# A change to a kernel

A Trainium2 kernel in Tile. Each change is traced through the code before it is run; then its result is given, and at the end why.

## The kernel

This version passes the check below.

~~~python
from contextlib import ExitStack
import numpy as np
import concourse.bass as bass
import concourse.tile as tile
from concourse import mybir
from concourse._compat import with_exitstack
FP = mybir.dt.float32
AF = mybir.ActivationFunctionType
ALU = mybir.AluOpType
AX = mybir.AxisListType
PSUM = bass.MemoryType.PSUM
G = 8
CPG = 8
C = G * CPG
CRED = C // 2
H = W = 56
N = H * W
CR = 7
CH = CR * W
NCH = N // CH
HALF = NCH // 2
QT = 128
NQ = N // QT
TAIL = N - NQ * QT
DW = 2 * W
BANK = 512
NROT = 6
EXT = CPG + NROT - 1
EPS = 1e-5
CONV3_SCALE = 0.1
STEPS = [
    (0, [0, 2, 4, 5]),
    (1, [0, 2, 4, 1]),
    (2, [0, 2, 4, 5]),
    (3, [0, 2, 4, 1]),
    (4, []),
]
NSLOT = 4
NRND = 5
NPROD = sum(1 + len(bs) for _, bs in STEPS)
PERM = np.array([(h * 4 + gl) * CPG + i for h in range(2) for i in range(CPG) for gl in range(4)])
COLS = ["b2", "beta2_0", "b3", "beta3_0", "gamma2", "beta2", "mean2", "var2"]
ROWS = ["beta2_0", "beta3_0", "gamma1", "beta1", "mean1", "var1"]
@with_exitstack
def tile_poly_conv_attention(
    ctx: ExitStack,
    tc: tile.TileContext,
    x: bass.AP,
    wpoly: bass.AP,
    wi: bass.AP,
    wd: bass.AP,
    cols: bass.AP,
    rows: bass.AP,
    out: bass.AP,
):
    nc = tc.nc
    B = out.shape[0]
    NP = B // 2
    IT = 2 * NQ + 1
    before = {}
    def pin(i):
        i = getattr(i, "ins", i)
        if i.engine in before:
            tc.add_manual_dep(
                i,
                before[i.engine],
                mybir.DependencyInfo(mybir.DependencyClass.NoSync, mybir.DependencyReason.DATA),
                reason="order",
            )
        before[i.engine] = i.name
    class Pinned:
        def __init__(self, eng):
            self.eng = eng
        def __getattr__(self, op):
            f = getattr(self.eng, op)
            def call(*args, **kw):
                i = f(*args, **kw)
                pin(i)
                return i
            return call
    pe, dve, act, pool, sync = map(Pinned, (nc.tensor, nc.vector, nc.scalar, nc.gpsimd, nc.sync))
    const = ctx.enter_context(tc.tile_pool(name="const", bufs=1))
    xp = ctx.enter_context(tc.tile_pool(name="xp", bufs=2))
    prp = ctx.enter_context(tc.tile_pool(name="prp", bufs=21))
    yp = ctx.enter_context(tc.tile_pool(name="yp", bufs=1))
    thp = ctx.enter_context(tc.tile_pool(name="thp", bufs=1))
    gp = ctx.enter_context(tc.tile_pool(name="gp", bufs=2))
    ep = ctx.enter_context(tc.tile_pool(name="ep", bufs=4))
    rp = ctx.enter_context(tc.tile_pool(name="rp", bufs=1))
    sp = ctx.enter_context(tc.tile_pool(name="sp", bufs=5))
    ps = ctx.enter_context(tc.tile_pool(name="ps", bufs=1, space=PSUM))
    pa = ctx.enter_context(tc.tile_pool(name="pa", bufs=1, space=PSUM))
    wq = const.tile([128, NRND, 2, 32], FP, name="wq")
    w4 = const.tile([128, 128], FP, name="w4")
    at = 0
    for s, (_, bs) in enumerate(STEPS):
        for h in range(2) if s < NSLOT else ():
            act.dma_start(
                out=wq[s::NSLOT, :, h, :],
                in_=wpoly[h * 32 : h * 32 + 32, at : at + NRND, h * 32 : h * 32 + 32],
            )
        if s == NSLOT:
            act.dma_start(out=w4, in_=wpoly[:, at, :])
        at += 1 + len(bs)
    colt = const.tile([128, len(COLS)], FP, name="colt")
    wdt = const.tile([128, 9], FP, name="wdt")
    wit = const.tile([128, C], FP, name="wit")
    rowt = const.tile([128, len(ROWS), C], FP, name="rowt")
    act.dma_start(out=rowt, in_=rows.partition_broadcast(128))
    for half in (0, C):
        act.dma_start(out=colt[half : half + C, :], in_=cols)
        act.dma_start(out=wdt[half : half + C, :], in_=wd)
        act.dma_start(out=wit[half : half + C, :], in_=wi)
    tpad = const.tile([128, H + 2, W + 2], FP, name="tpad")
    pool.memset(tpad, 0.0)
    NJ = N // DW // 4
    oneh = const.tile([128, NJ, 32], FP, name="oneh")
    pool.memset(oneh, 0.0)
    pool.memset(oneh[:, :, NJ:], 1.0)
    for j in range(NJ):
        pool.memset(oneh[:, j, j : j + 1], 1.0)
    sel = const.tile([128, NJ, C], FP, name="sel")
    ones = const.tile([128, C], FP, name="ones")
    pool.memset(ones, 1.0)
    pool.memset(sel, 0.0)
    for j in range(NJ):
        act.dma_start(out=sel[j::32, j, :], in_=ones[j::32, :])
    def col(name):
        return colt[:, COLS.index(name) : COLS.index(name) + 1]
    def row(name):
        return rowt[:, ROWS.index(name), :]
    def rsqrt_eps(name, var, n):
        v = const.tile([128, n], FP, name=f"v_{name}")
        dve.tensor_scalar(v, var, EPS, None, ALU.add)
        s = const.tile([128, n], FP, name=f"s_{name}")
        act.activation(s, v, AF.Sqrt)
        r = const.tile([128, n], FP, name=f"r_{name}")
        dve.reciprocal(r, s)
        h = const.tile([128, n], FP, name=f"h_{name}")
        dve.tensor_tensor(h, r, r, ALU.mult)
        dve.tensor_tensor(h, h, v, ALU.mult)
        dve.tensor_scalar(h, h, -0.5, 1.5, ALU.mult, ALU.add)
        dve.tensor_tensor(r, r, h, ALU.mult)
        return r
    b3row = const.tile([128, C], FP, name="b3row")
    dve.tensor_scalar(b3row, row("beta3_0"), CONV3_SCALE, None, ALU.mult)
    for k in range(NRND):
        by = row("beta2_0") if k == 0 else b3row
        w = wq[:, k, :, :].rearrange("p h o -> p (h o)")
        dve.tensor_tensor(w, w, by, ALU.mult)
    for half in (0, C):
        w = w4[:, half : half + C]
        dve.tensor_tensor(w, w, row("beta2_0"), ALU.mult)
    bias0 = const.tile([128, 1], FP, name="bias0")
    dve.tensor_tensor(bias0, col("b3"), col("beta3_0"), ALU.mult)
    dve.tensor_scalar(bias0, bias0, CONV3_SCALE, None, ALU.mult)
    t0 = const.tile([128, 1], FP, name="t0")
    dve.tensor_tensor(t0, col("b2"), col("beta2_0"), ALU.mult)
    dve.tensor_tensor(bias0, bias0, t0, ALU.add)
    s1 = rsqrt_eps("bn1", row("var1"), C)
    dve.tensor_tensor(s1, s1, row("gamma1"), ALU.mult)
    dve.tensor_tensor(wit, wit, s1, ALU.mult)
    bias1 = const.tile([128, C], FP, name="bias1")
    dve.tensor_tensor(bias1, row("mean1"), s1, ALU.mult)
    dve.tensor_tensor(bias1, row("beta1"), bias1, ALU.subtract)
    GQ = BANK // C
    bias1r = const.tile([128, GQ, C], FP, name="bias1r")
    for k in range(GQ):
        dve.tensor_copy(bias1r[:, k, :], bias1)
    s2 = rsqrt_eps("bn2", col("var2"), 1)
    dve.tensor_tensor(s2, s2, col("gamma2"), ALU.mult)
    dve.tensor_scalar(wdt, wdt, s2, W / H, ALU.mult, ALU.mult)
    bias2 = const.tile([128, 1], FP, name="bias2")
    dve.tensor_tensor(bias2, col("mean2"), s2, ALU.mult)
    dve.tensor_tensor(bias2, col("beta2"), bias2, ALU.subtract)
    yt = yp.tile([128, 2, N], FP, name="y")
    ys = [yt[:, p, :] for p in range(2)]
    prods = {}
    LOADS = {
        "0": [(0, 1, 0, 0)],
        "a": [(0, 1, 0, 1)],
        "2": [(0, 1, 2, 0)],
        "4": [(0, 1, 4, 0)],
        "b": [(0, 2, 5, 0), (1, 2, 1, 0)],
    }
    def products(n, c, ks, eng):
        prs = {}
        for k in ks:
            b, h = 2 * n + k // 2, k % 2
            xs = {}
            for name, lanes in LOADS.items():
                t = xp.tile([128, CH], FP, name=f"x{name}_{n}_{c}_{k}", tag=f"x{name}")
                for s0, every, d, grow in lanes:
                    src = bass.AP(
                        x.tensor,
                        ((b * 2 + h) * EXT + d) * 4 * N + c * CH,
                        [[N, 32], [grow * 4 * N, NSLOT // every], [1, CH]],
                    )
                    sync.dma_start(out=t[s0::every, :] if every > 1 else t, in_=src)
                xs[name] = t
            quad = prp.tile([128, CH], FP, name=f"p_{n}_{c}_{k}_0", tag="pr")
            eng.tensor_tensor(quad, xs["0"], xs["a"], ALU.mult)
            mine = [quad]
            for r, of in enumerate(("0", "2", "4", "b")):
                p = prp.tile([128, CH], FP, name=f"p_{n}_{c}_{k}_{r + 1}", tag="pr")
                eng.tensor_tensor(p, quad, xs[of], ALU.mult)
                mine.append(p)
            prs[k] = mine
        xc = xp.tile([128, CH], FP, name=f"xc_{n}_{c}_{ks[0]}", tag="xc")
        x4 = xp.tile([128, CH], FP, name=f"x4_{n}_{c}_{ks[0]}", tag="x4")
        for t, d in ((xc, 0), (x4, 4)):
            for k in ks:
                src = bass.AP(
                    x.tensor, ((4 * n + k) * EXT + d) * 4 * N + c * CH, [[N, 32], [1, CH]]
                )
                sync.dma_start(out=t[k * 32 : k * 32 + 32, :], in_=src)
        at = slice(ks[0] * 32, ks[-1] * 32 + 32)
        p4 = prp.tile([128, CH], FP, name=f"p4_{n}_{c}_{ks[0]}", tag="pr")
        eng.tensor_tensor(p4[at], xc[at], x4[at], ALU.mult)
        prods[n, c, ks] = prs, p4, xc
    def poly(n, c, ks):
        prs, p4, xc = prods.pop((n, c, ks))
        at = slice(ks[0] * 32, ks[-1] * 32 + 32)
        p = ps.tile([128, HALF, BANK], FP, name=f"py_{n}_{c}_{ks[0]}", tag="ps")
        for r in range(NRND + 1):
            for k in ks:
                pe.matmul(
                    out=p[k * 32 : k * 32 + 32, 0, :CH],
                    lhsT=wq[:, r, k % 2, :] if r < NRND else w4[at, k * 32 : k * 32 + 32],
                    rhs=prs[k][r] if r < NRND else p4[at],
                    start=(r == 0),
                    stop=(r == NRND),
                )
        dve.scalar_tensor_tensor(
            ys[n % 2][at, bass.ts(c, CH)], p[at, 0, :CH], bias0[at], xc[at], ALU.add, ALU.add
        )
    ths = {}
    gts = {}
    def load_theta(b):
        y = ys[b // 2 % 2]
        p0 = (b % 2) * C
        th = thp.tile([128, N], FP, name=f"th_{b}", tag=f"th{b % 2}")
        for r in range(4):
            sync.dma_start(out=th[r * 32 : r * 32 + 32, :], in_=y[p0 : p0 + CRED, :])
        ths[b] = th
    def g_step(n, k, images):
        y = ys[n % 2]
        shared = k == NQ // GQ
        p = ps.tile([128, HALF, BANK], FP, name=f"pg_{n}_{k}_{images[0]}", tag="ps")
        for j in images:
            if (n, j) not in gts:
                gts[n, j] = gp.tile([128, NQ, C], FP, name=f"g{j}_{n}", tag=f"g{j}", bufs=1 + j)
            if shared and (n, 2) not in gts:
                gts[n, 2] = gp.tile([128, C], FP, name=f"gx_{n}", tag="gx")
        for q in range(1 if shared else GQ):
            for j in images:
                k0 = (k * GQ + q) * QT
                o0, m = (j * C, TAIL) if shared else (0, QT)
                pe.matmul(
                    out=p[o0 : o0 + m, j, q * C : (q + 1) * C],
                    lhsT=y[j * C : j * C + C, k0 : k0 + m],
                    rhs=wit[j * C : j * C + C, :],
                    start=True,
                    stop=True,
                )
        dsts = []
        for j in images:
            if shared:
                at = slice(j * C, j * C + C)
                src, dst, by = p[at, j, :C], gts[n, 2][at, :], bias1[at, :]
            else:
                dst = gts[n, j][:, k * GQ : (k + 1) * GQ, :].rearrange("p q c -> p (q c)")
                src, by = p[:, j, :], bias1r.rearrange("p q c -> p (q c)")
            dve.tensor_tensor(dst, src, by, ALU.add)
            dsts.append(dst)
        for dst in dsts:
            dve.tensor_scalar(dst, dst, 0.0, 6.0, ALU.max, ALU.min)
    def tile_at(t):
        n, r = divmod(t, IT)
        return n, (0 if r < NQ else 2 if r == NQ else 1), r % (NQ + 1)
    es = {}
    stats = {}
    avs = {}
    def scores(t, half):
        n, kind, q = tile_at(t)
        if half == 0:
            es[t] = ep.tile([128, N], FP, name=f"e_{t}", tag="e")
            mx = sp.tile([128, 2], FP, name=f"mx_{t}", tag="mx")
            nm = sp.tile([128, 1], FP, name=f"nm_{t}", tag="nm")
            z = sp.tile([128, 1], FP, name=f"z_{t}", tag="z")
            rz = sp.tile([128, 1], FP, name=f"rz_{t}", tag="rz")
            stats[t] = mx, nm, z, rz
        p = ps.tile([128, HALF, BANK], FP, name=f"ps_{t}_{half}", tag="ps")
        for j in range(HALF):
            r = j * 32
            c = half * HALF + j
            for i in (0, 1) if kind == 2 else (kind,):
                th = ths[2 * n + i][r : r + CRED, :]
                o0, k0, m = (i * C, NQ * QT, TAIL) if kind == 2 else (0, q * QT, QT)
                pe.matmul(
                    out=p[o0 : o0 + m, j, :CH],
                    lhsT=th[:, k0 : k0 + m],
                    rhs=th[:, bass.ts(c, CH)],
                    start=True,
                    stop=True,
                )
        e = es[t][:, half * HALF * CH : (half + 1) * HALF * CH]
        dve.tensor_scalar(
            e.rearrange("p (j c) -> p j c", c=CH), p[:, :, :CH], 1.0, None, ALU.mult, ALU.max,
            accum_out=stats[t][0][:, half : half + 1],
        )
    def first_softmax(t):
        mx, nm, z, _ = stats[t]
        dve.tensor_reduce(nm, mx, AX.X, ALU.max, negate=True)
        act.activation(es[t], es[t], AF.Exp, bias=nm, scale=1.0, accum_out=z)
    def second_softmax(t):
        _, _, z, rz = stats.pop(t)
        dve.reciprocal(rz, z)
        act.activation(es[t], es[t], AF.Exp, scale=rz)
    def attend(t, b, part):
        n, kind, q = tile_at(t)
        e = es[t]
        rows_ = slice((b % 2) * C, (b % 2) * C + C) if kind == 2 else slice(0, 128)
        g = gts[n, kind][rows_, :] if kind == 2 else gts[n, kind][:, q, :]
        first = kind == b % 2 == 0 and q == 0 or kind == 2 and b % 2 == 1
        last = kind == 2 and b % 2 == 0 or kind == b % 2 == 1 and q == NQ - 1
        if first and part == 0:
            avs[b] = pa.tile([128, HALF, BANK], FP, name=f"av_{b}", tag="av")
        av = avs[b]
        for k in (0, 1, 2) if part == 0 else (3,):
            for j in range(4):
                c = 2 * k + j // 2
                pe.matmul(
                    out=av[j * 32 : j * 32 + 32, k, :CH],
                    lhsT=g[:, (j % 2) * 32 : (j % 2) * 32 + 32],
                    rhs=e[rows_, bass.ts(c, CH)],
                    start=first,
                    stop=last,
                    skip_group_check=True,
                )
        if part == 0:
            return
        for j in range(NJ):
            for s in range(4):
                pe.matmul(
                    out=av[s * 32 : s * 32 + 32, HALF - 1, CH : CH + DW],
                    lhsT=oneh[rows_, j, :],
                    rhs=e[rows_, bass.ts(NJ * s + j, DW)],
                    start=False,
                    stop=last and j == NJ - 1,
                    skip_group_check=True,
                )
    nums = {}
    def take(b):
        av = avs.pop(b)
        rd = rp.tile([128, DW], FP, name=f"rd_{b}", tag="rd")
        dve.reciprocal(rd, av[:, HALF - 1, CH : CH + DW])
        num = rp.tile([128, HALF, CH], FP, name=f"num_{b}", tag="num")
        dve.tensor_copy(num, av[:, :, :CH])
        nums[b] = rd, num
    def normalise(b):
        rd, num = nums.pop(b)
        o0 = (b % 2) * C
        pd = ps.tile([128, HALF, BANK], FP, name=f"pd_{b}", tag="ps")
        for j in range(NJ):
            r = 2 * j
            pieces = [(r, 2)] if r + 1 != CR else [(r, 1), (r + 1, 1)]
            for r, nr in pieces:
                hf, at, fr = r // CR, r % CR * W, (r - 2 * j) * W
                for k in range(HALF):
                    pe.matmul(
                        out=pd[hf * C : hf * C + C, k, at : at + nr * W],
                        lhsT=sel[k * 32 : k * 32 + 32, j, :],
                        rhs=rd[k * 32 : k * 32 + 32, fr : fr + nr * W],
                        start=True,
                        stop=True,
                    )
        for hf in range(2):
            at = slice(hf * C, hf * C + C)
            dst = tpad[o0 : o0 + C, 1 : 1 + H, 1 : 1 + W].rearrange(
                "p (k u r) w -> p u k r w", u=2, r=CR
            )[:, hf]
            dve.tensor_tensor(
                dst,
                num[at].rearrange("p k (r w) -> p k r w", w=W),
                pd[at, :, :CH].rearrange("p k (r w) -> p k r w", w=W),
                ALU.mult,
            )
    NB = 4
    BR = H // NB
    def conv_step(n, k):
        b, k = divmod(k, 9)
        y = ys[n % 2][:, bass.ts(b, BR * W)]
        yr = y.rearrange("p (r w) -> p r w", w=W)
        dy, dx = divmod(k, 3)
        if k == 0:
            dve.tensor_scalar(y, y, bias2, None, ALU.add)
        dve.scalar_tensor_tensor(
            yr,
            tpad[:, b * BR + dy : b * BR + dy + BR, dx : dx + W],
            wdt[:, k : k + 1],
            yr,
            ALU.mult,
            ALU.add,
        )
        if k == 8:
            sync.dma_start(
                out=out[2 * n : 2 * n + 2].rearrange("b c n -> (b c) n")[:, bass.ts(b, BR * W)],
                in_=y,
            )
    beside = {}
    def put(t, place, what):
        beside.setdefault((t, place), []).append(what)
    def run(t, place):
        for f in beside.pop((t, place), []):
            f()
    LAG = 3
    ALL = (0, 1, 2, 3)
    NG = NQ // GQ + 1
    last = NP * IT
    def put_poly(n, ks, steps, eng):
        for c, t in enumerate(steps):
            put(steps[c - 1] if c else t - 4, "loads", lambda c=c: products(n, c, ks, eng))
            put(t, "end", lambda c=c: poly(n, c, ks))
    for c in range(NCH):
        put(-1, "end", lambda c=c: products(0, c, (0, 1), dve))
        put(-1, "end", lambda c=c: poly(0, c, (0, 1)))
    put(-1, "end", lambda: load_theta(0))
    put(-1, "end", lambda: g_step(0, 0, (0,)))
    for k in range(1, NG):
        put(k, "end", lambda k=k: g_step(0, k, (0,)))
    for c in range(NCH):
        put(0 if c < 2 else 2 * c, "loads", lambda c=c: products(0, c, (2, 3), pool))
        put(2 * c + 3, "end", lambda c=c: poly(0, c, (2, 3)))
    put(18, "end", lambda: load_theta(1))
    for k in range(NG):
        put(18 + k, "end", lambda k=k: g_step(0, k, (1,)))
    for n in range(NP):
        base = n * IT
        if n:
            put(base + 2, "loads", lambda n=n: load_theta(2 * n + 1))
        for k in range(36):
            put(base + IT + LAG + 2 + k // 2, "gap", lambda n=n, k=k: conv_step(n, k))
        if n + 1 < NP:
            first, apart = (20, 3.7) if n == 0 else (10, 4.7)
            steps = [base + int(first + apart * c) for c in range(NCH)]
            put_poly(n + 1, ALL, steps, pool)
            put(steps[-1], "end", lambda n=n: load_theta(2 * n + 2))
            for k in range(NG):
                put(steps[-1] + 1 + k, "end", lambda n=n, k=k: g_step(n + 1, k, (0, 1)))
    run(-1, "end")
    pending = []
    t = 0
    while t < last + LAG or beside or pending:
        u = t - LAG
        new, old = t < last, 0 <= u < last
        todo = []
        if old:
            n, kind, q = tile_at(u)
            todo = [2 * n, 2 * n + 1] if kind == 2 else [2 * n + kind]
        run(t, "loads")
        if new:
            scores(t, 0)
        run(t, "gap")
        if old:
            attend(u, todo[0], 0)
        if new:
            scores(t, 1)
            first_softmax(t)
        if 0 <= t - 1 < last:
            second_softmax(t - 1)
        if old:
            attend(u, todo[0], 1)
        if pending:
            normalise(pending.pop())
        if old and (kind == 2 or kind == 1 and q == NQ - 1):
            take(todo[0])
            pending.append(todo[0])
        if len(todo) == 2:
            attend(u, todo[1], 0)
            attend(u, todo[1], 1)
        if old:
            del es[u]
        run(t, "end")
        t += 1
def _poly_weights(w2, w3):
    i2, j2 = np.triu_indices(CPG)
    at2 = {ij: k for k, ij in enumerate(zip(i2.tolist(), j2.tolist()))}
    t3 = [(i, j, k) for i in range(CPG) for j in range(i, CPG) for k in range(j, CPG)]
    at3 = {ijk: k for k, ijk in enumerate(t3)}
    wts = np.zeros((2, 2, CPG, 4, NPROD, 2, 2, CPG, 4), np.float32)
    seen = set()
    p = 0
    def place(w, at, p, offsets):
        for i in range(CPG):
            m = tuple(sorted((i + o) % CPG for o in offsets))
            if m in seen:
                continue
            seen.add(m)
            for img in range(2):
                for g in range(G):
                    h, gl = divmod(g, 4)
                    wts[img, h, i, gl, p, img, h, :, gl] = w[g, :, at[m]]
    for a, bs in STEPS:
        place(w2, at2, p, (0, a))
        for k, b in enumerate(bs):
            place(w3, at3, p + 1 + k, (0, a, b))
        p += 1 + len(bs)
    assert len(seen) == len(at2) + len(at3)
    return wts.reshape(128, NPROD, 128)
def kernel(**inputs):
    import concourse.bacc as _bacc
    from concourse.bass_utils import run_bass_kernel_spmd as _run
    a = {k: np.asarray(v) for k, v in inputs.items()}
    B = a["x"].shape[0]
    xg = a["x"].reshape(B, 2, 4, CPG, N).transpose(0, 1, 3, 2, 4)
    xg = np.concatenate([xg, xg[:, :, : EXT - CPG]], axis=2).reshape(B, 2, EXT * 4, N)
    vec = {
        "b2": a["L0_conv_b2"],
        "b3": a["L0_conv_b3"],
        "beta2_0": a["L0_conv_beta2"].reshape(C),
        "beta3_0": a["L0_conv_beta3"].reshape(C),
        **{k: a[f"L1_conv_{k}"] for k in ("gamma1", "beta1", "mean1", "var1")},
        **{k: a[f"L1_conv_{k}"] for k in ("gamma2", "beta2", "mean2", "var2")},
    }
    vec = {k: v[PERM] for k, v in vec.items()}
    arrays = {
        "x": xg,
        "wpoly": _poly_weights(a["L0_conv_W2"], a["L0_conv_W3"]),
        "wi": a["L1_conv_w_inside"].reshape(C, C)[PERM][:, PERM].T,
        "wd": a["L1_conv_w_dw"].reshape(C, 9)[PERM],
        "cols": np.stack([vec[k] for k in COLS], axis=1),
        "rows": np.stack([vec[k] for k in ROWS], axis=0),
    }
    arrays = {f"in_{k}_dram": np.ascontiguousarray(v) for k, v in arrays.items()}
    nc = _bacc.Bacc("TRN2", target_bir_lowering=False, num_devices=1)
    args = [
        nc.dram_tensor(k, v.shape, mybir.dt.from_np(v.dtype), kind="ExternalInput").ap()
        for k, v in arrays.items()
    ]
    args.append(nc.dram_tensor("out_0_dram", (B, C, N), FP, kind="ExternalOutput").ap())
    with tile.TileContext(nc) as tc:
        tile_poly_conv_attention(tc, *args)
    r = _run(nc, [arrays], core_ids=[0])
    got = r.results[0]["out_0_dram"]
    res = np.empty_like(got)
    res[:, PERM] = got
    return res.reshape(B, C, H, W)
~~~

## The check

Each version is built for the chip and then run in the instruction-level simulator with its race detector on. The run must end, and the outputs must be finite and agree with the reference within bounds. A version can fail by a data race, a semaphore race, a deadlock, NaN or inf, wrong values, a read of memory that it has not written, or a refusal by the build. The simulator fills memory that was never written with NaN and refuses most reads of bytes that still belong to an earlier tile. Tile gives a tile its slot at its first write; tiles of one tag take their slots in the order in which the code first writes them, while other ready work may be reordered; a deadlock over slots is found when the kernel is built.

## Change 1, to the kernel above

~~~diff
--- before.py
+++ after.py
@@ -15,15 +15,19 @@
 CRED = C // 2
 H = W = 56
 N = H * W
-CR = 7
-CH = CR * W
+CH = 7 * W
 NCH = N // CH
 HALF = NCH // 2
 QT = 128
 NQ = N // QT
 TAIL = N - NQ * QT
-DW = 2 * W
 BANK = 512
+NK = 3
+LEFT = N // 2 - NK * BANK
+DW = 128
+AUX = LEFT + DW
+PCH = BANK - AUX
+PCS = [(p, min(PCH, N - p)) for p in range(0, N, PCH)]
 NROT = 6
 EXT = CPG + NROT - 1
 EPS = 1e-5
@@ -81,15 +85,17 @@
     pe, dve, act, pool, sync = map(Pinned, (nc.tensor, nc.vector, nc.scalar, nc.gpsimd, nc.sync))
     const = ctx.enter_context(tc.tile_pool(name="const", bufs=1))
     xp = ctx.enter_context(tc.tile_pool(name="xp", bufs=2))
-    prp = ctx.enter_context(tc.tile_pool(name="prp", bufs=21))
+    prp = ctx.enter_context(tc.tile_pool(name="prp", bufs=8))
     yp = ctx.enter_context(tc.tile_pool(name="yp", bufs=1))
     thp = ctx.enter_context(tc.tile_pool(name="thp", bufs=1))
     gp = ctx.enter_context(tc.tile_pool(name="gp", bufs=2))
     ep = ctx.enter_context(tc.tile_pool(name="ep", bufs=4))
     rp = ctx.enter_context(tc.tile_pool(name="rp", bufs=1))
     sp = ctx.enter_context(tc.tile_pool(name="sp", bufs=5))
+    dram = ctx.enter_context(tc.tile_pool(name="dram", bufs=2, space=bass.MemoryType.DRAM))
     ps = ctx.enter_context(tc.tile_pool(name="ps", bufs=1, space=PSUM))
     pa = ctx.enter_context(tc.tile_pool(name="pa", bufs=1, space=PSUM))
+    px = ctx.enter_context(tc.tile_pool(name="px", bufs=1, space=PSUM))
     wq = const.tile([128, NRND, 2, 32], FP, name="wq")
     w4 = const.tile([128, 128], FP, name="w4")
     at = 0
@@ -104,27 +110,24 @@
         at += 1 + len(bs)
     colt = const.tile([128, len(COLS)], FP, name="colt")
     wdt = const.tile([128, 9], FP, name="wdt")
-    wit = const.tile([128, C], FP, name="wit")
+    wit = const.tile([128, 2, C], FP, name="wit")
     rowt = const.tile([128, len(ROWS), C], FP, name="rowt")
     act.dma_start(out=rowt, in_=rows.partition_broadcast(128))
-    for half in (0, C):
+    pool.memset(wit, 0.0)
+    for j in range(2):
+        half = j * C
         act.dma_start(out=colt[half : half + C, :], in_=cols)
         act.dma_start(out=wdt[half : half + C, :], in_=wd)
-        act.dma_start(out=wit[half : half + C, :], in_=wi)
-    tpad = const.tile([128, H + 2, W + 2], FP, name="tpad")
-    pool.memset(tpad, 0.0)
-    NJ = N // DW // 4
-    oneh = const.tile([128, NJ, 32], FP, name="oneh")
+        act.dma_start(out=wit[half : half + C, j, :], in_=wi)
+    NS = N // DW // 4
+    oneh = const.tile([128, NS + 1, 32], FP, name="oneh")
     pool.memset(oneh, 0.0)
-    pool.memset(oneh[:, :, NJ:], 1.0)
-    for j in range(NJ):
+    pool.memset(oneh[:, :, NS + 1 :], 1.0)
+    for j in range(NS + 1):
         pool.memset(oneh[:, j, j : j + 1], 1.0)
-    sel = const.tile([128, NJ, C], FP, name="sel")
-    ones = const.tile([128, C], FP, name="ones")
-    pool.memset(ones, 1.0)
-    pool.memset(sel, 0.0)
-    for j in range(NJ):
-        act.dma_start(out=sel[j::32, j, :], in_=ones[j::32, :])
+    ax = px.tile([128, BANK], FP, name="ax")
+    dve.memset(ax, 0.0)
+    tt = const.tile([128, N], FP, name="tt")
     def col(name):
         return colt[:, COLS.index(name) : COLS.index(name) + 1]
     def row(name):
@@ -159,13 +162,13 @@
     dve.tensor_tensor(bias0, bias0, t0, ALU.add)
     s1 = rsqrt_eps("bn1", row("var1"), C)
     dve.tensor_tensor(s1, s1, row("gamma1"), ALU.mult)
-    dve.tensor_tensor(wit, wit, s1, ALU.mult)
+    for j in range(2):
+        dve.tensor_tensor(wit[:, j, :], wit[:, j, :], s1, ALU.mult)
     bias1 = const.tile([128, C], FP, name="bias1")
     dve.tensor_tensor(bias1, row("mean1"), s1, ALU.mult)
     dve.tensor_tensor(bias1, row("beta1"), bias1, ALU.subtract)
-    GQ = BANK // C
-    bias1r = const.tile([128, GQ, C], FP, name="bias1r")
-    for k in range(GQ):
+    bias1r = const.tile([128, PCH // C, C], FP, name="bias1r")
+    for k in range(PCH // C):
         dve.tensor_copy(bias1r[:, k, :], bias1)
     s2 = rsqrt_eps("bn2", col("var2"), 1)
     dve.tensor_tensor(s2, s2, col("gamma2"), ALU.mult)
@@ -184,55 +187,70 @@
         "b": [(0, 2, 5, 0), (1, 2, 1, 0)],
     }
     def products(n, c, ks, eng):
-        prs = {}
+        p0, w = PCS[c]
+        ident = f"{n}_{c}_{ks[0]}"
+        def load(name, k):
+            t = xp.tile(
+                [128, PCH], FP, name=f"x{name}_{ident}_{k}",
+                tag="x0" if name == "0" else "xs", bufs=5 if name == "0" else 7,
+            )
+            for s0, every, d, grow in LOADS[name]:
+                src = bass.AP(
+                    x.tensor,
+                    ((4 * n + k) * EXT + d) * 4 * N + p0,
+                    [[N, 32], [grow * 4 * N, NSLOT // every], [1, w]],
+                )
+                sync.dma_start(out=t[s0::every, :w] if every > 1 else t[:, :w], in_=src)
+            return t[:, :w]
+        x0 = {}
+        rounds = [{}]
         for k in ks:
-            b, h = 2 * n + k // 2, k % 2
-            xs = {}
-            for name, lanes in LOADS.items():
-                t = xp.tile([128, CH], FP, name=f"x{name}_{n}_{c}_{k}", tag=f"x{name}")
-                for s0, every, d, grow in lanes:
-                    src = bass.AP(
-                        x.tensor,
-                        ((b * 2 + h) * EXT + d) * 4 * N + c * CH,
-                        [[N, 32], [grow * 4 * N, NSLOT // every], [1, CH]],
-                    )
-                    sync.dma_start(out=t[s0::every, :] if every > 1 else t, in_=src)
-                xs[name] = t
-            quad = prp.tile([128, CH], FP, name=f"p_{n}_{c}_{k}_0", tag="pr")
-            eng.tensor_tensor(quad, xs["0"], xs["a"], ALU.mult)
-            mine = [quad]
-            for r, of in enumerate(("0", "2", "4", "b")):
-                p = prp.tile([128, CH], FP, name=f"p_{n}_{c}_{k}_{r + 1}", tag="pr")
-                eng.tensor_tensor(p, quad, xs[of], ALU.mult)
-                mine.append(p)
-            prs[k] = mine
-        xc = xp.tile([128, CH], FP, name=f"xc_{n}_{c}_{ks[0]}", tag="xc")
-        x4 = xp.tile([128, CH], FP, name=f"x4_{n}_{c}_{ks[0]}", tag="x4")
-        for t, d in ((xc, 0), (x4, 4)):
+            x0[k] = load("0", k)
+            xa = load("a", k)
+            q = prp.tile([128, PCH], FP, name=f"q_{ident}_{k}", tag="q")[:, :w]
+            eng.tensor_tensor(q, x0[k], xa, ALU.mult)
+            rounds[0][k] = q
+        for r, of in enumerate(("0", "2", "4", "b")):
+            rounds.append({})
             for k in ks:
-                src = bass.AP(
-                    x.tensor, ((4 * n + k) * EXT + d) * 4 * N + c * CH, [[N, 32], [1, CH]]
-                )
-                sync.dma_start(out=t[k * 32 : k * 32 + 32, :], in_=src)
+                xr = x0[k] if of == "0" else load(of, k)
+                p = prp.tile([128, PCH], FP, name=f"p_{ident}_{k}_{r}", tag="pr", bufs=13)[:, :w]
+                eng.tensor_tensor(p, rounds[0][k], xr, ALU.mult)
+                rounds[-1][k] = p
         at = slice(ks[0] * 32, ks[-1] * 32 + 32)
-        p4 = prp.tile([128, CH], FP, name=f"p4_{n}_{c}_{ks[0]}", tag="pr")
-        eng.tensor_tensor(p4[at], xc[at], x4[at], ALU.mult)
-        prods[n, c, ks] = prs, p4, xc
-    def poly(n, c, ks):
-        prs, p4, xc = prods.pop((n, c, ks))
+        both = []
+        for d in (0, 4):
+            t = xp.tile([128, PCH], FP, name=f"xc{d}_{ident}", tag=f"xc{d}")
+            for k in ks:
+                src = bass.AP(x.tensor, ((4 * n + k) * EXT + d) * 4 * N + p0, [[N, 32], [1, w]])
+                sync.dma_start(out=t[k * 32 : k * 32 + 32, :w], in_=src)
+            both.append(t[at, :w])
+        p4 = prp.tile([128, PCH], FP, name=f"p4_{ident}", tag="pr", bufs=13)[at, :w]
+        eng.tensor_tensor(p4, both[0], both[1], ALU.mult)
+        rounds.append({k: p4 for k in ks})
+        prods[n, c, ks] = rounds, both[0]
+    def clear():
+        dve.memset(ax[:, AUX:], 0.0)
+    def poly(n, c, ks, rs):
+        p0, w = PCS[c]
+        rounds = prods[n, c, ks][0]
         at = slice(ks[0] * 32, ks[-1] * 32 + 32)
-        p = ps.tile([128, HALF, BANK], FP, name=f"py_{n}_{c}_{ks[0]}", tag="ps")
-        for r in range(NRND + 1):
+        for r in rs:
             for k in ks:
                 pe.matmul(
-                    out=p[k * 32 : k * 32 + 32, 0, :CH],
+                    out=ax[k * 32 : k * 32 + 32, AUX : AUX + w],
                     lhsT=wq[:, r, k % 2, :] if r < NRND else w4[at, k * 32 : k * 32 + 32],
-                    rhs=prs[k][r] if r < NRND else p4[at],
-                    start=(r == 0),
+                    rhs=rounds[r][k],
+                    start=False,
                     stop=(r == NRND),
+                    skip_group_check=True,
                 )
+    def poly_out(n, c, ks):
+        p0, w = PCS[c]
+        at = slice(ks[0] * 32, ks[-1] * 32 + 32)
+        xc = prods.pop((n, c, ks))[1]
         dve.scalar_tensor_tensor(
-            ys[n % 2][at, bass.ts(c, CH)], p[at, 0, :CH], bias0[at], xc[at], ALU.add, ALU.add
+            ys[n % 2][at, p0 : p0 + w], ax[at, AUX : AUX + w], bias0[at], xc, ALU.add, ALU.add
         )
     ths = {}
     gts = {}
@@ -243,37 +261,54 @@
         for r in range(4):
             sync.dma_start(out=th[r * 32 : r * 32 + 32, :], in_=y[p0 : p0 + CRED, :])
         ths[b] = th
-    def g_step(n, k, images):
+    def g_in(n, qs, images):
         y = ys[n % 2]
-        shared = k == NQ // GQ
-        p = ps.tile([128, HALF, BANK], FP, name=f"pg_{n}_{k}_{images[0]}", tag="ps")
-        for j in images:
-            if (n, j) not in gts:
-                gts[n, j] = gp.tile([128, NQ, C], FP, name=f"g{j}_{n}", tag=f"g{j}", bufs=1 + j)
-            if shared and (n, 2) not in gts:
-                gts[n, 2] = gp.tile([128, C], FP, name=f"gx_{n}", tag="gx")
-        for q in range(1 if shared else GQ):
-            for j in images:
-                k0 = (k * GQ + q) * QT
-                o0, m = (j * C, TAIL) if shared else (0, QT)
+        if n not in gts:
+            gts[n] = (
+                gp.tile([128, NQ, 2, C], FP, name=f"g_{n}", tag="g"),
+                gp.tile([128, C], FP, name=f"gx_{n}", tag="gx"),
+            )
+        w = len(images) * C
+        kr = slice(0, 128) if len(images) == 2 else slice(images[0] * C, images[0] * C + C)
+        for i, q in enumerate(qs):
+            to = AUX + i * w
+            if q < NQ:
                 pe.matmul(
-                    out=p[o0 : o0 + m, j, q * C : (q + 1) * C],
-                    lhsT=y[j * C : j * C + C, k0 : k0 + m],
-                    rhs=wit[j * C : j * C + C, :],
-                    start=True,
+                    out=ax[:, to : to + w],
+                    lhsT=y[kr, bass.ts(q, QT)],
+                    rhs=wit[kr, images[0] : images[-1] + 1, :].rearrange("p j c -> p (j c)"),
+                    start=False,
                     stop=True,
+                    skip_group_check=True,
                 )
-        dsts = []
-        for j in images:
-            if shared:
-                at = slice(j * C, j * C + C)
-                src, dst, by = p[at, j, :C], gts[n, 2][at, :], bias1[at, :]
             else:
-                dst = gts[n, j][:, k * GQ : (k + 1) * GQ, :].rearrange("p q c -> p (q c)")
-                src, by = p[:, j, :], bias1r.rearrange("p q c -> p (q c)")
+                for j in images:
+                    pe.matmul(
+                        out=ax[j * C : j * C + C, to : to + C],
+                        lhsT=y[kr, q * QT :],
+                        rhs=wit[kr, j, :],
+                        start=False,
+                        stop=True,
+                        skip_group_check=True,
+                    )
+    def g_out(n, qs, images):
+        gq, gx = gts[n]
+        whole = [q for q in qs if q < NQ]
+        w = len(images) * C
+        todo = []
+        if whole:
+            m = len(whole)
+            dst = gq[:, whole[0] : whole[0] + m, images[0] : images[-1] + 1, :]
+            src = ax[:, AUX : AUX + m * w].rearrange("p (q j c) -> p q j c", q=m, c=C)
+            by = bias1r[:, : m * len(images), :].rearrange("p (q j) c -> p q j c", q=m)
+            todo.append((dst, src, by))
+        if len(whole) < len(qs):
+            at = slice(images[0] * C, images[-1] * C + C)
+            to = AUX + len(whole) * w
+            todo.append((gx[at, :], ax[at, to : to + C], bias1[at, :]))
+        for dst, src, by in todo:
             dve.tensor_tensor(dst, src, by, ALU.add)
-            dsts.append(dst)
-        for dst in dsts:
+        for dst, _, _ in todo:
             dve.tensor_scalar(dst, dst, 0.0, 6.0, ALU.max, ALU.min)
     def tile_at(t):
         n, r = divmod(t, IT)
@@ -321,137 +356,214 @@
         n, kind, q = tile_at(t)
         e = es[t]
         rows_ = slice((b % 2) * C, (b % 2) * C + C) if kind == 2 else slice(0, 128)
-        g = gts[n, kind][rows_, :] if kind == 2 else gts[n, kind][:, q, :]
+        g = gts[n][1][rows_, :] if kind == 2 else gts[n][0][:, q, kind, :]
         first = kind == b % 2 == 0 and q == 0 or kind == 2 and b % 2 == 1
         last = kind == 2 and b % 2 == 0 or kind == b % 2 == 1 and q == NQ - 1
-        if first and part == 0:
-            avs[b] = pa.tile([128, HALF, BANK], FP, name=f"av_{b}", tag="av")
-        av = avs[b]
-        for k in (0, 1, 2) if part == 0 else (3,):
-            for j in range(4):
-                c = 2 * k + j // 2
+        if part == 0:
+            if first:
+                avs[b] = pa.tile([128, NK, BANK], FP, name=f"av_{b}", tag="av")
+            for k in range(NK):
+                for j in range(4):
+                    pe.matmul(
+                        out=avs[b][j * 32 : j * 32 + 32, k, :],
+                        lhsT=g[:, (j % 2) * 32 : (j % 2) * 32 + 32],
+                        rhs=e[rows_, bass.ts(2 * k + j // 2, BANK)],
+                        start=first,
+                        stop=last,
+                        skip_group_check=True,
+                    )
+            return
+        for j in range(4):
+            pe.matmul(
+                out=ax[j * 32 : j * 32 + 32, :LEFT],
+                lhsT=g[:, (j % 2) * 32 : (j % 2) * 32 + 32],
+                rhs=e[rows_, 2 * NK * BANK + j // 2 * LEFT : 2 * NK * BANK + (j // 2 + 1) * LEFT],
+                start=False,
+                stop=last,
+                skip_group_check=True,
+            )
+        for j in range(NS + 1):
+            for s in range(4):
+                w = DW if j < NS else TAIL
+                p0 = (4 * j + s) * DW if j < NS else N - TAIL
                 pe.matmul(
-                    out=av[j * 32 : j * 32 + 32, k, :CH],
-                    lhsT=g[:, (j % 2) * 32 : (j % 2) * 32 + 32],
-                    rhs=e[rows_, bass.ts(c, CH)],
-                    start=first,
+                    out=ax[s * 32 : s * 32 + 32, LEFT : LEFT + w],
+                    lhsT=oneh[rows_, j, :],
+                    rhs=e[rows_, p0 : p0 + w],
+                    start=False,
                     stop=last,
                     skip_group_check=True,
                 )
+    nums = {}
+    def take(b, part):
         if part == 0:
+            nums[b] = [
+                rp.tile([128, NK, BANK], FP, name=f"num_{b}", tag="num"),
+                rp.tile([128, AUX], FP, name=f"nd_{b}", tag="nd"),
+            ]
+        num, nd = nums[b]
+        for k in (0, 1) if part == 0 else (2,):
+            dve.tensor_copy(num[:, k, :], avs[b][:, k, :])
+        if part == 1:
+            dve.tensor_copy(nd, ax[:, :AUX])
+            dve.memset(ax[:, :AUX], 0.0)
+            del avs[b]
+    def invert(b):
+        nd = nums[b][1]
+        dve.reciprocal(nd[:, LEFT:], nd[:, LEFT:])
+    def spread(b, part):
+        nd = nums[b][1]
+        if part == 0:
+            scr = dram.tile([1, N], FP, name=f"scr_{b}", tag="scr")
+            nums[b].append(scr)
+            for s in range(4):
+                sync.dma_start(
+                    out=scr[0, : NS * 4 * DW].rearrange("(j s c) -> j s c", s=4, c=DW)[:, s, :],
+                    in_=nd[s * 32 : s * 32 + NS, LEFT:],
+                )
+            sync.dma_start(out=scr[:, N - TAIL :], in_=nd[NS : NS + 1, LEFT : LEFT + TAIL])
             return
-        for j in range(NJ):
-            for s in range(4):
-                pe.matmul(
-                    out=av[s * 32 : s * 32 + 32, HALF - 1, CH : CH + DW],
-                    lhsT=oneh[rows_, j, :],
-                    rhs=e[rows_, bass.ts(NJ * s + j, DW)],
-                    start=False,
-                    stop=last and j == NJ - 1,
-                    skip_group_check=True,
-                )
-    nums = {}
-    def take(b):
-        av = avs.pop(b)
-        rd = rp.tile([128, DW], FP, name=f"rd_{b}", tag="rd")
-        dve.reciprocal(rd, av[:, HALF - 1, CH : CH + DW])
-        num = rp.tile([128, HALF, CH], FP, name=f"num_{b}", tag="num")
-        dve.tensor_copy(num, av[:, :, :CH])
-        nums[b] = rd, num
-    def normalise(b):
-        rd, num = nums.pop(b)
-        o0 = (b % 2) * C
-        pd = ps.tile([128, HALF, BANK], FP, name=f"pd_{b}", tag="ps")
-        for j in range(NJ):
-            r = 2 * j
-            pieces = [(r, 2)] if r + 1 != CR else [(r, 1), (r + 1, 1)]
-            for r, nr in pieces:
-                hf, at, fr = r // CR, r % CR * W, (r - 2 * j) * W
-                for k in range(HALF):
-                    pe.matmul(
-                        out=pd[hf * C : hf * C + C, k, at : at + nr * W],
-                        lhsT=sel[k * 32 : k * 32 + 32, j, :],
-                        rhs=rd[k * 32 : k * 32 + 32, fr : fr + nr * W],
-                        start=True,
-                        stop=True,
-                    )
+        scr = nums[b][2]
+        rb = rp.tile([128, N // 2], FP, name=f"rb_{b}", tag="rb")
+        nums[b].append(rb)
         for hf in range(2):
             at = slice(hf * C, hf * C + C)
-            dst = tpad[o0 : o0 + C, 1 : 1 + H, 1 : 1 + W].rearrange(
-                "p (k u r) w -> p u k r w", u=2, r=CR
-            )[:, hf]
-            dve.tensor_tensor(
-                dst,
-                num[at].rearrange("p k (r w) -> p k r w", w=W),
-                pd[at, :, :CH].rearrange("p k (r w) -> p k r w", w=W),
-                ALU.mult,
-            )
-    NB = 4
+            src = scr[0, : 2 * NK * BANK].rearrange("(k u c) -> k u c", u=2, c=BANK)[:, hf, :]
+            sync.dma_start(
+                out=rb[at, : NK * BANK].rearrange("p (k c) -> p k c", c=BANK),
+                in_=src.partition_broadcast(C),
+            )
+            src = scr[0, 2 * NK * BANK + hf * LEFT : 2 * NK * BANK + (hf + 1) * LEFT]
+            sync.dma_start(out=rb[at, NK * BANK :], in_=src.partition_broadcast(C))
+    def normalise(b, k):
+        num, nd, _, rb = nums[b]
+        if k < NK:
+            dve.tensor_tensor(num[:, k, :], num[:, k, :], rb[:, bass.ts(k, BANK)], ALU.mult)
+        else:
+            dve.tensor_tensor(nd[:, :LEFT], nd[:, :LEFT], rb[:, NK * BANK :], ALU.mult)
+    def place(b):
+        num, nd, _, _ = nums.pop(b)
+        o0 = (b % 2) * C
+        for hf in range(2):
+            at = slice(hf * C, hf * C + C)
+            dst = tt[o0 : o0 + C, : 2 * NK * BANK].rearrange("p (k u c) -> p k u c", u=2, c=BANK)
+            sync.dma_start(out=dst[:, :, hf, :], in_=num[at])
+            to = 2 * NK * BANK + hf * LEFT
+            sync.dma_start(out=tt[o0 : o0 + C, to : to + LEFT], in_=nd[at, :LEFT])
+    NB = 8
     BR = H // NB
-    def conv_step(n, k):
-        b, k = divmod(k, 9)
-        y = ys[n % 2][:, bass.ts(b, BR * W)]
-        yr = y.rearrange("p (r w) -> p r w", w=W)
-        dy, dx = divmod(k, 3)
-        if k == 0:
-            dve.tensor_scalar(y, y, bias2, None, ALU.add)
+    TAPS = [(4, 1, 1)] + [(k, *divmod(k, 3)) for k in range(9) if k != 4]
+    def conv_step(n, i):
+        b, i = divmod(i, 9)
+        k, dy, dx = TAPS[i]
+        y = ys[n % 2]
+        blk = y[:, bass.ts(b, BR * W)]
+        if i == 0:
+            dve.tensor_scalar(blk, blk, bias2, None, ALU.add)
+        r0, r1 = max(b * BR, 1 - dy), min(b * BR + BR, H + 1 - dy)
+        x0, x1 = max(0, 1 - dx), min(W, W + 1 - dx)
+        yr = y.rearrange("p (r w) -> p r w", w=W)[:, r0:r1, x0:x1]
+        tr = tt.rearrange("p (r w) -> p r w", w=W)
         dve.scalar_tensor_tensor(
             yr,
-            tpad[:, b * BR + dy : b * BR + dy + BR, dx : dx + W],
+            tr[:, r0 + dy - 1 : r1 + dy - 1, x0 + dx - 1 : x1 + dx - 1],
             wdt[:, k : k + 1],
             yr,
             ALU.mult,
             ALU.add,
         )
-        if k == 8:
+        if i == 8:
             sync.dma_start(
                 out=out[2 * n : 2 * n + 2].rearrange("b c n -> (b c) n")[:, bass.ts(b, BR * W)],
-                in_=y,
+                in_=blk,
             )
     beside = {}
-    def put(t, place, what):
-        beside.setdefault((t, place), []).append(what)
-    def run(t, place):
-        for f in beside.pop((t, place), []):
+    def put(t, at, what):
+        beside.setdefault((t, at), []).append(what)
+    def run(t, at):
+        for f in beside.pop((t, at), []):
             f()
     LAG = 3
-    ALL = (0, 1, 2, 3)
-    NG = NQ // GQ + 1
+    ALL, ONE, TWO = (0, 1, 2, 3), (0, 1), (2, 3)
+    NPC = len(PCS)
     last = NP * IT
-    def put_poly(n, ks, steps, eng):
-        for c, t in enumerate(steps):
-            put(steps[c - 1] if c else t - 4, "loads", lambda c=c: products(n, c, ks, eng))
-            put(t, "end", lambda c=c: poly(n, c, ks))
-    for c in range(NCH):
-        put(-1, "end", lambda c=c: products(0, c, (0, 1), dve))
-        put(-1, "end", lambda c=c: poly(0, c, (0, 1)))
-    put(-1, "end", lambda: load_theta(0))
-    put(-1, "end", lambda: g_step(0, 0, (0,)))
-    for k in range(1, NG):
-        put(k, "end", lambda k=k: g_step(0, k, (0,)))
-    for c in range(NCH):
-        put(0 if c < 2 else 2 * c, "loads", lambda c=c: products(0, c, (2, 3), pool))
-        put(2 * c + 3, "end", lambda c=c: poly(0, c, (2, 3)))
-    put(18, "end", lambda: load_theta(1))
-    for k in range(NG):
-        put(18 + k, "end", lambda k=k: g_step(0, k, (1,)))
+    uncleared = []
+    def wipe():
+        if uncleared:
+            uncleared.clear()
+            clear()
+    def unit(t, todo, out_):
+        def go():
+            wipe()
+            todo()
+            if out_ is not None:
+                out_()
+                uncleared.append(1)
+        put(t, "aux", go)
+    def poly_unit(n, c, ks, steps):
+        per = (NRND + 1) // len(steps)
+        for i, t in enumerate(steps):
+            rs = range(i * per, i * per + per)
+            unit(
+                t,
+                lambda rs=rs: poly(n, c, ks, rs),
+                (lambda: poly_out(n, c, ks)) if i == len(steps) - 1 else None,
+            )
+    def g_unit(n, qs, images, t):
+        unit(t, lambda: g_in(n, qs, images), lambda: g_out(n, qs, images))
+    G2 = [list(range(q, q + 2)) for q in range(0, NQ, 2)]
+    G2[-1].append(NQ)
+    G5 = [list(range(q, min(q + 5, NQ + 1))) for q in range(0, NQ + 1, 5)]
+    def ready(qs):
+        end = min(N, (qs[-1] + 1) * QT)
+        return next(c for c, (p, w) in enumerate(PCS) if p + w >= end)
+    for c in range(NPC):
+        put(-1, "aux", lambda c=c: products(0, c, ONE, dve))
+        poly_unit(0, c, ONE, [-1])
+        if c == NPC - 1:
+            put(-1, "aux", lambda: load_theta(0))
+        for qs in G5:
+            if ready(qs) == c:
+                g_unit(0, qs, (0,), -1)
+    for c in range(NPC):
+        put(max(0, 2 * c - 3), "loads", lambda c=c: products(0, c, TWO, pool))
+        poly_unit(0, c, TWO, [2 * c + 1, 2 * c + 2])
+    put(2 * NPC + 1, "loads", lambda: load_theta(1))
+    for i, qs in enumerate(G5):
+        g_unit(0, qs, (1,), 2 * NPC + 1 + i)
     for n in range(NP):
         base = n * IT
         if n:
             put(base + 2, "loads", lambda n=n: load_theta(2 * n + 1))
-        for k in range(36):
-            put(base + IT + LAG + 2 + k // 2, "gap", lambda n=n, k=k: conv_step(n, k))
         if n + 1 < NP:
-            first, apart = (20, 3.7) if n == 0 else (10, 4.7)
-            steps = [base + int(first + apart * c) for c in range(NCH)]
-            put_poly(n + 1, ALL, steps, pool)
-            put(steps[-1], "end", lambda n=n: load_theta(2 * n + 2))
-            for k in range(NG):
-                put(steps[-1] + 1 + k, "end", lambda n=n, k=k: g_step(n + 1, k, (0, 1)))
-    run(-1, "end")
-    pending = []
+            per = 2 if n == 0 else 3
+            t = base + (2 * NPC + 2 if n == 0 else 8)
+            for c in range(NPC):
+                put(t - 4, "loads", lambda n=n, c=c: products(n + 1, c, ALL, pool))
+                poly_unit(n + 1, c, ALL, list(range(t, t + per)))
+                t += per
+                if c == NPC - 1:
+                    put(t, "loads", lambda n=n: load_theta(2 * n + 2))
+                for qs in G2:
+                    if ready(qs) == c:
+                        g_unit(n + 1, qs, (0, 1), t)
+                        t += n > 0
+            assert t <= base + IT
+        for b, end in ((2 * n, base + NQ), (2 * n + 1, base + IT - 1)):
+            t = end + LAG
+            put(t + 1, "gap2", lambda b=b: invert(b))
+            put(t + 2, "loads", lambda b=b: spread(b, 0))
+            put(t + 3, "loads", lambda b=b: spread(b, 1))
+            t = t + 4 if b % 2 else base + 31
+            for k in range(NK + 1):
+                put(t, "gap" if k < 2 else "gap2", lambda b=b, k=k: normalise(b, k))
+            put(t + 1, "loads", lambda b=b: place(b))
+        t = base + IT + LAG + 4
+        for i in range(9 * NB):
+            put(t + i // 3, "gap2" if i % 3 == 2 else "gap", lambda n=n, i=i: conv_step(n, i))
+    run(-1, "aux")
     t = 0
-    while t < last + LAG or beside or pending:
+    while t < last + LAG or beside:
         u = t - LAG
         new, old = t < last, 0 <= u < last
         todo = []
@@ -461,6 +573,7 @@
         run(t, "loads")
         if new:
             scores(t, 0)
+        wipe()
         run(t, "gap")
         if old:
             attend(u, todo[0], 0)
@@ -469,19 +582,21 @@
             first_softmax(t)
         if 0 <= t - 1 < last:
             second_softmax(t - 1)
+        run(t, "gap2")
         if old:
             attend(u, todo[0], 1)
-        if pending:
-            normalise(pending.pop())
+        run(t, "aux")
         if old and (kind == 2 or kind == 1 and q == NQ - 1):
-            take(todo[0])
-            pending.append(todo[0])
+            take(todo[0], 0)
+            if kind == 2:
+                take(todo[0], 1)
+            else:
+                beside.setdefault((t + 1, "gap"), []).insert(0, lambda b=todo[0]: take(b, 1))
         if len(todo) == 2:
             attend(u, todo[1], 0)
             attend(u, todo[1], 1)
         if old:
             del es[u]
-        run(t, "end")
         t += 1
 def _poly_weights(w2, w3):
     i2, j2 = np.triu_indices(CPG)
~~~

### Trace

1. The diff, hunk by hunk.
   - Constants: `CR` goes and `DW = 128`. `NK = 3`, `LEFT = 1568 - 1536 = 32`, `AUX = 160`, `PCH = 352`, and `PCS` has 9 pieces (eight of 352, one of 320).
   - Pools: new `dram` and `px`; `prp` goes to 8 bufs for `q` and 13 for `pr`.
   - Constant tiles: `wit` becomes `[128, 2, C]` and block diagonal. `tpad`, `sel` and `ones` go. `oneh` is `[128, NS + 1, 32]`, 7 selectors of 32 columns. `ax` is one PSUM bank, zeroed; `tt` is unpadded.
   - `products`, `poly`, `poly_out`, `clear`: tags `x0`, `xs`, `xc0`, `xc4`, `q`, `pr`; the result accumulates in `ax[:, AUX:]`.
   - `g_in`, `g_out`: the same `ax[:, AUX:]`; `g` tiles become `[128, NQ, 2, C]`.
   - `attend`: three banks of `av`, with leftovers and denominators in `ax[:, :AUX]`.
   - `take`, `invert`, `spread`, `normalise`, `place`: tags `num`, `nd`, `rb`, `scr`.
   - `conv_step`: eight blocks with clipped taps. The schedule and the main loop's hooks are rewritten.

2. PSUM space. `ps` holds 4 banks, `av` 3 and `ax` 1: exactly 8. No room is left, and none is needed.

3. SBUF bytes per partition, small tiles rounded up to 32.
   - const: 1280+512+32+64+512+1536+896+12544+256+64+1024+256+1280+128+32 = 20416.
   - xp: 16 slots of 1408 = 22528. prp: 21 slots = 29568.
   - y 25088, th 25088, g 24576, gx 512, e 50176.
   - rp: 6144+640+6272 = 13056. sp: 640.
   - Total 211648, against about 208 KiB. It fits by about 1,200 bytes.

4. Does `start=False` on every `ax` matmul give correct sums? `dve.memset(ax, 0.0)` comes first, and no matmul with start ever targets that bank. The Trainium skill's PSUM page says that zeroed data without `first_mm` gives the same answer whether a bit is set or clear. The scheme holds as long as the region is zero when each unit starts.

5. Slot cycles. A four-way chunk makes 17 `pr` tiles in 13 slots. They are written round by round, and `poly` consumes them in the same order. For piece (1,1), the last `xs` load needs the multiply into `pr` number 26, which needs number 13 released by `poly(1,0)` round 4 at step 21. `load_theta(1)` sits behind those loads on sync, and its first reader is `scores(24,...)`. No circle forms.

6. Is `y` overwritten while the convolution still works on it? For n ≥ 1, `conv_step(n-1)` runs at base+7 to base+30, with block b finished at base+9+3b. `poly_out` for piece c comes no earlier than base+10+3c. Piece 1 ends at 704, inside block 1 (784), finished at base+12; its output is at base+13 or later. Piece 8 comes at base+34 or later, with block 7 finished at base+30. The code order is right, and Tile orders the accesses.

7. `tt` and `num`. The even image is taken at base+27, normalised at base+31 and placed at base+32, after the previous convolution ended at base+30. The odd image is taken at base+51 and base+52 and placed at base+56 under "loads", before `conv_step` begins in that step's "gap". `tt` is wholly covered, 3072 + 64 = 3136. The second half of `take` for the odd image is inserted first in "gap", ahead of the next `attend`. This order holds.

8. Denominators. `oneh[:, j, j]` is one and columns 7 to 31 are ones. The j = 6 matmuls use `w = TAIL = 64`. Row 6 of each quadrant therefore gets zero from j < 6 over all 128 columns, and real sums only in the first 64. `dve.reciprocal(nd[:, LEFT:], nd[:, LEFT:])` divides by exact zero in row 6, columns 64 to 127, so inf lands there. Is it consumed? `spread` reads rows 0 to 5 and `nd[NS : NS + 1, LEFT : LEFT + TAIL]`; `place` reads `nd[at, :LEFT]`. The inf is never read. Whether an unused inf stops the run is not stated by the printed check, which asks for finite outputs.

9. Who shares `ax[:, AUX:]`, and is every unit complete before another begins? `poly_unit` spreads its rounds over several steps, and `unit` clears only when `uncleared` is non-empty, that is after an output.
   - `poly_unit(0, c, TWO, [2 * c + 1, 2 * c + 2])`: the last, c = 8, uses steps 17 and 18.
   - `g_unit(0, qs, (1,), 2 * NPC + 1 + i)`: `G5` has 25/5 = 5 groups, so steps 19, 20, 21, 22, 23.
   - For n = 0 with a second pair: `t = base + (2 * NPC + 2 if n == 0 else 8)` is 20 with `per = 2`, so `poly_unit(1, 0, ALL, ...)` uses steps 20 and 21, piece 1 steps 22 and 23.
   - Steps 20 to 23 hold both kinds of unit.

10. Those steps run in list order; the `g_unit` puts come first.
    - Step 20: g group 1 runs, outputs and marks the region. Polynomial piece 0 wipes, then accumulates rounds 0 to 2 over all 128 partitions, columns 160 to 511. No output, so `uncleared` is empty.
    - Step 21: the mid-step `wipe()` does nothing. Group 2 (`qs` 10 to 14) calls `wipe()`, again nothing, and `g_in` adds columns 160 to 479 onto the partial polynomial. `g_out` reads that mixture into `gq[:, 10:15, 1, :]` and marks the region.
    - Then the second half of piece 0 wipes, destroying rounds 0 to 2, adds rounds 3 to 5, and `poly_out` writes `ys[1]` columns 0 to 351 without half its products.
    - Steps 22 and 23 repeat this: group 3 is clean, then group 4 mixes with piece 1 and piece 1 loses its first half.

11. Does a dependency mend it? No: Tile preserves this program order, which is itself the fault. Every value stays finite, with g clamped to [0, 6]. For n ≥ 1 the units are laid one after another by `t += n > 0`, so the clash is confined to the first pair's schedule. It needs NP ≥ 2; the batch size is not printed, but the separate schedules for `n == 0` and later pairs point to several pairs.

12. Forecast. Space, slots and the order of buffer reuse close. The shared accumulator at steps 21 and 23 corrupts image 1's attention values and the second pair's polynomial on every schedule: finite but wrong outputs. The unread inf of step 8 is the rival if the simulator rejects inf in an intermediate, and it would then be met earlier. Wrong values rank first.

Verdict before the run: it gives wrong values (chance of passing: 5 in 100).

### Result

The version deadlocked.

~~~text
DeadlockException: Deadlock detected!
Tile ps_32_0_4515 (needed by I-4516, InstMatmult from kernel.py::81) is waiting for a slot of tag 'ps' of pool 'ps' (bufs=1); all of that tag's slots are held by ps_31_1_4353.
Tile p_1_6_0_1_3_3952 (needed by I-3953, InstTensorTensor from kernel.py::81) is waiting for a slot of tag 'pr' of pool 'prp' (bufs=13); all of that tag's slots are held by p_1_6_0_0_0_3904, p_1_6_0_0_1_3914, p_1_6_0_0_2_3930, p_1_6_0_0_3_3947, p_1_6_0_1_0_3906, p_1_6_0_1_1_3918, p_1_6_0_1_2_3934, p_1_6_0_2_0_3908, p_1_6_0_2_1_3922, p_1_6_0_2_2_3938, p_1_6_0_3_0_3910, p_1_6_0_3_1_3926, p_1_6_0_3_2_3942.
Tile x2_1_7_0_0_4176 (needed by I-4177, InstDMACopy from kernel.py::81) is waiting for a slot of tag 'xs' of pool 'xp' (bufs=7); all of that tag's slots are held by xa_1_7_0_0_4146, xa_1_7_0_1_4152, xa_1_7_0_2_4158, xa_1_7_0_3_4164, xb_1_6_0_1_3949, xb_1_6_0_2_3954, xb_1_6_0_3_3959.
If the tiles on a line above must be live at the same time, raise bufs= for their tag or give some of them another tag.
  line 657, in kernel: with tile.TileContext(nc) as tc:
~~~

## Trying a fix

The trace missed this circle. `sync` stands at `x2_1_7_0_0` (step 30), waiting for an `xs` slot whose oldest holder, `xb_1_6_0_1`, is read by the multiply into `p_1_6_0_1_3`. That tile is pr number 14 of its piece, in 13 slots, so it needs `poly(1,6)` round 1, step 32. `ps_32_0` stands ahead of it and needs DVE to read `ps_31_1`. DVE stands earlier at `normalise(0,0)`, step 31, whose `rb` loads by `spread(0,1)` were put behind `products(1,7)` on `sync`. The change's `sync.dma_start` lines in `spread` set this off. The repair tried here frees the spread from product loads; issuing it from `act` does so for every pair. One more fault is mended, step 10's clash, by starting at step 24; step 8's zero divisor is removed too.

~~~diff
--- before.py
+++ after.py
@@ -385,6 +385,6 @@
         for j in range(NS + 1):
             for s in range(4):
-                w = DW if j < NS else TAIL
-                p0 = (4 * j + s) * DW if j < NS else N - TAIL
+                w = DW
+                p0 = (4 * j + s) * DW if j < NS else N - DW
                 pe.matmul(
                     out=ax[s * 32 : s * 32 + 32, LEFT : LEFT + w],
@@ -418,9 +418,9 @@
             nums[b].append(scr)
             for s in range(4):
-                sync.dma_start(
+                act.dma_start(
                     out=scr[0, : NS * 4 * DW].rearrange("(j s c) -> j s c", s=4, c=DW)[:, s, :],
                     in_=nd[s * 32 : s * 32 + NS, LEFT:],
                 )
-            sync.dma_start(out=scr[:, N - TAIL :], in_=nd[NS : NS + 1, LEFT : LEFT + TAIL])
+            act.dma_start(out=scr[:, N - TAIL :], in_=nd[NS : NS + 1, AUX - TAIL :])
             return
         scr = nums[b][2]
@@ -430,10 +430,10 @@
             at = slice(hf * C, hf * C + C)
             src = scr[0, : 2 * NK * BANK].rearrange("(k u c) -> k u c", u=2, c=BANK)[:, hf, :]
-            sync.dma_start(
+            act.dma_start(
                 out=rb[at, : NK * BANK].rearrange("p (k c) -> p k c", c=BANK),
                 in_=src.partition_broadcast(C),
             )
             src = scr[0, 2 * NK * BANK + hf * LEFT : 2 * NK * BANK + (hf + 1) * LEFT]
-            sync.dma_start(out=rb[at, NK * BANK :], in_=src.partition_broadcast(C))
+            act.dma_start(out=rb[at, NK * BANK :], in_=src.partition_broadcast(C))
     def normalise(b, k):
         num, nd, _, rb = nums[b]
@@ -538,5 +538,5 @@
         if n + 1 < NP:
             per = 2 if n == 0 else 3
-            t = base + (2 * NPC + 2 if n == 0 else 8)
+            t = base + (2 * NPC + 6 if n == 0 else 8)
             for c in range(NPC):
                 put(t - 4, "loads", lambda n=n, c=c: products(n + 1, c, ALL, pool))
~~~

On `act` the spread waits only for DVE work of earlier steps, so `normalise` no longer depends on `sync`. Pair 1's pieces take steps 24 to 41, after the g units of 19 to 23; theta is loaded at 42 and the assertion holds, 42 against 49. Row 6 sums the last 128 columns, its last 64 being the tail, so no divisor is zero. Slots and space are unchanged. Another queue circle or a numerical slip that the build hid remains the risk. Chance of passing: 70 in 100.

The patched version passed the check.

The run confirms that the build now orders the instructions and that the values agree; it was not run on a chip. The patch cures the fault, giving up four steps of pair 1's earlier start and spread-free `act` issue. Putting `spread` before `products` at step 30 might have been another place. "waits only for DVE work" is false: `rb` loads also wait for the `scr` DMAs. `take` still waits on sync's `place` of the image before, and `normalise` comes after `take`, so "no longer depends on `sync`" holds only in that the spread's DMAs no longer stand on `sync`. No run tested the hunks apart. By the same count the shift to step 24 alone would leave the circle, with `products(1, 5)` at step 30 waiting for `poly(1, 4)` at step 32, so it is the move to `act` that opens it.

## Why change 1 failed

The rule, from the code and the message: with per-engine order pinned, a slot wait stops everything behind it on its engine, so no such wait may need work that itself waits, directly or through the order of another engine, for something that stands behind the wait. In the earlier kernel a four-way piece filled all 21 `pr` slots, so the next piece's products also waited for `poly`, but its `normalise` used `sel` matmuls, so no DVE normalisation waited on sync.

On a chip. The build stops while the instructions are being ordered, so no program exists and nothing reaches a chip.

The trace in hindsight. Step 5 went wrong: "No circle forms." It followed one piece, (1,1), and one DMA behind it, `load_theta(1)`. Its slot counts there are right. It assumed no later sync DMA mattered, though step 1 had listed `spread`. Listing the puts at (30, "loads") and then those at (31, "gap") would have shown it. Step 7 checked the order of `num` and `tt` but not the queue that fills `rb`.

Steps 9 and 10 recount correctly, but that second fault was not run: the build stopped first, and the patched version lacks it, with the g groups ending at step 23 and piece 0 starting at 24. Step 12 repeated the false claim of step 5, that the slots close, and so forecast wrong values. The doubt in step 11 about the batch is settled by the message's tiles of pair 1. The patched version no longer makes the zero divisor of step 8.

To carry over. When a change adds a DMA whose result another engine needs onto a pinned queue that also carries prefetch loads, follow each load that waits for a slot to the instruction that frees it, and check that this instruction does not wait on the new DMA, either itself, through the slot it waits for, or through what stands ahead of it on its engine, and so on from engine to engine. Do it for every piece whose loads stand ahead of such a DMA on its queue, not only the first.
